# A change to a kernel

A Trainium2 kernel in Tile for eight cores. Each change is traced through the code before it is run; then its result is given, and at the end why.

## The inputs

From the reference program:

~~~python
kernel_name = 'mk_seq_preln_d1_jaxref_r8_5135a7'
~~~

The reference program's inputs, by name, type and shape, before any split over the cores:

~~~text
L0_attn_x: bfloat16 [32, 256, 128]
L0_attn_Wq: bfloat16 [128, 1024]
L0_attn_bq: bfloat16 [1024]
L0_attn_Wk: bfloat16 [128, 1024]
L0_attn_bk: bfloat16 [1024]
L0_attn_Wv: bfloat16 [128, 1024]
L0_attn_bv: bfloat16 [1024]
L0_attn_Wo: bfloat16 [1024, 128]
L0_attn_bo: bfloat16 [128]
L0_ffn_w_gate: bfloat16 [352, 128]
L0_ffn_w_up: bfloat16 [352, 128]
L0_ffn_w_down: bfloat16 [128, 352]
~~~

## The kernel

This version passes the check below.

~~~python
import contextlib
from concourse import bass, mybir
from concourse.kernels.custom_comms.operand import get_peer_info
from concourse.libnrt import PhysicalAddress
from concourse.replica_groups import logical_to_physical_core_id
F32 = mybir.dt.float32
BF = mybir.dt.bfloat16
FP16 = mybir.dt.float16
U16 = mybir.dt.uint16
ALU = mybir.AluOpType
ACTF = mybir.ActivationFunctionType
AX = mybir.AxisListType
OFF = 1.0 / 16.0
EPS = 1e-5
NB = 4
WS = 16.0
D = 128
HD = 1024
I = 352
NBLK_I = I // 16
NSEND = 8
JS = I // 8
FW = 2 * JS + 48
WR = 112
LEAD = 9000.0
GROUPS = [(0, 0, 2), (1, 0, 2), (2, 0, 2), (3, 0, 1), (3, 1, 1)]
LAT = {"PE": 0, "DVE": 127, "ACT": 120, "POOL": 110, "SP": 0, "DMA": 0, "NET": 0, "NOP": 0}
XLAT = 195
WINDOW = 200
LOAD = {"PE": 0, "DVE": 1.0, "ACT": 0.2, "POOL": 0, "SP": 0, "DMA": 0, "NET": 0, "NOP": 0}
class Plan:
    def __init__(self):
        self.ops, self.writers, self.lead, self.vlead = [], {}, 0.0, None
    def op(self, alts, r=(), w=(), alloc=None, free=(), at=0, mode=0):
        k = len(self.ops)
        lead = self.lead if self.vlead is None or alts[0][0] == "PE" else self.vlead
        deps = sorted({d for key in r for d in self.writers[key]})
        for key in w:
            self.writers.setdefault(key, []).append(k)
        self.ops.append(dict(alts=alts, deps=deps, alloc=alloc, free=free, at=at, lead=lead, w=w, mode=mode))
        return k
    def priorities(self):
        ops = self.ops
        n = len(ops)
        tail = [0.0] * n
        for k in reversed(range(n)):
            o = ops[k]
            a = o["alts"][0]
            tail[k] += a[1]
            for d in o["deps"]:
                e = ops[d]["alts"][0][0]
                tail[d] = max(tail[d], tail[k] + (LAT[e] if e == a[0] else XLAT))
        return [tail[k] + ops[k]["lead"] for k in range(n)]
    def schedule(self, nbanks, prio):
        ops = self.ops
        n = len(ops)
        lat = lambda a, b: LAT[a] if a == b else XLAT
        succ = [[] for _ in range(n)]
        for k, o in enumerate(ops):
            for d in o["deps"]:
                succ[d].append(k)
        left = [len(o["deps"]) for o in ops]
        pool = {k for k in range(n) if left[k] == 0}
        clock, banks, owner, order = {}, [0.0] * nbanks, {}, []
        self.busy = {}
        while pool:
            cand = []
            for k in pool:
                o = ops[k]
                t0 = o["at"]
                if o["alloc"]:
                    free = [x for x in banks if x is not None]
                    if not free:
                        continue
                    t0 = max(t0, min(free))
                pick = None
                for eng, dur, fn, *cond in o["alts"]:
                    if cond and (ops[cond[0][0]]["alt"] != 0) != cond[0][1]:
                        continue
                    t = max(t0, clock.get(eng, 0))
                    for d in o["deps"]:
                        t = max(t, ops[d]["end"] + lat(ops[d]["eng"], eng))
                    if eng == "PE":
                        dur = dur * (0.43 if t < 17000 else 0.53 if t < 38000 else 0.65)
                    cost = t + dur * (1 + LOAD[eng])
                    if pick is None or cost < pick[5]:
                        pick = (t, k, eng, t + dur, fn, cost)
                cand.append(pick)
            first = min(cand)
            best = min((c for c in cand if c[2] == first[2] and c[0] <= first[0] + WINDOW), key=lambda c: -prio[c[1]])
            t, k, eng, end, fn, _ = best
            o = ops[k]
            pool.discard(k)
            if o["alloc"]:
                i = min((x, i) for i, x in enumerate(banks) if x is not None)[1]
                banks[i] = None
                owner[o["alloc"]] = i
                o["bank"] = i
            o["end"], o["eng"], o["fn"], o["t0"] = end, eng, fn, t
            o["alt"] = [a[2] for a in o["alts"]].index(fn)
            self.busy[eng] = self.busy.get(eng, 0) + end - t
            if eng != "NOP":
                clock[eng] = end
            for key in o["free"]:
                banks[owner[key]] = end + XLAT
            order.append((t, len(order), k))
            for j in succ[k]:
                left[j] -= 1
                if left[j] == 0:
                    pool.add(j)
        assert len(order) == n
        return max(clock.values()), [(k, ops[k]["fn"], ops[k].get("bank")) for _, _, k in sorted(order)]
KCH = [(0, 128), (128, 128), (256, 96)]
def input_shard_spec():
    return {
        "L0_attn_x": (("core_a", "core_b", "hbm"), None, None),
        "L0_ffn_w_down": (("core_a", "core_b", "hbm"), None),
    }
def kernel(tc, ins, outs):
    nc = tc.nc
    with contextlib.ExitStack() as stack:
        cp = stack.enter_context(tc.tile_pool(name="const", bufs=1))
        banks = [
            stack.enter_context(tc.tile_pool(name="ps%d" % i, bufs=1, space=bass.MemoryType.PSUM)) for i in range(8)
        ]
        every = [cp.tile([128, 7, 2 * D], BF, name="every%d" % b) for b in range(NB)]
        wall = cp.tile([128, 8, FW], FP16, name="wall")
        cc = stack.enter_context(
            tc.collective(
                replica_groups=[list(range(8))], shared_outs=[e[:] for e in every] + [wall[:]], sems=NB + 1
            )
        )
        stack.enter_context(tc.manual_schedule())
        body(tc, ins, outs, cp, banks, every, wall, cc)
def body(tc, ins, outs, cp, banks, every, wall, cc):
    nc = tc.nc
    out = outs[0]
    x_in = ins["L0_attn_x"]
    P = Plan()
    op = P.op
    T = {}
    def sb(key, shape, dt=F32):
        T[key] = cp.tile(shape, dt, name=key)
        return T[key]
    def shared(key, shape, dt=F32):
        return T[key] if key in T else sb(key, shape, dt)
    sil = cp.tile([128, 1], F32, name="sil")
    nc.vector.memset(sil[:], 0.0)
    nc.scalar.activation(sil[:], sil[:], ACTF.Silu)
    wz = cp.tile([128, 512], BF, name="wz")
    nc.vector.memset(wz[:], 0.0)
    brow = cp.tile([128, 3, HD], BF, name="brow")
    for j in range(2):
        nc.vector.memset(brow[:, j, :], 0.0)
    for hf in range(2):
        nc.scalar.copy(brow[:, 2, hf * 512 : hf * 512 + 512], wz[:])
    orow = cp.tile([128, 128], BF, name="orow")
    nc.vector.memset(orow[:], 0.0)
    nc.vector.memset(orow[0:1, :], 1.0 / (128 * OFF))
    ident = cp.tile([128, 128], F32, name="ident")
    nc.gpsimd.memset(ident[:], 0.0)
    nc.gpsimd.affine_select(
        out=ident[:], in_=ident[:], compare_op=ALU.not_equal, fill=1.0, base=0,
        pattern=[[-1, 128]], channel_multiplier=1,
    )
    cmat = cp.tile([128, 128], BF, name="cmat")
    nc.vector.tensor_scalar(out=cmat[:], in0=ident[:], scalar1=-1.0 / 128, scalar2=None, op0=ALU.add)
    identb = cp.tile([128, 128], BF, name="identb")
    nc.vector.tensor_copy(identb[:], ident[:])
    identh = cp.tile([128, 128], FP16, name="identh")
    nc.vector.tensor_copy(identh[:], ident[:])
    mhalf = cp.tile([128, 16], F32, name="mhalf")
    nc.gpsimd.memset(mhalf[:], -0.5)
    x_sb = cp.tile([128, NB, 2, D], BF, name="x_sb")
    wk = cp.tile([D, HD], BF, name="wk")
    wv = cp.tile([D, HD], BF, name="wv")
    wq = cp.tile([D, HD], BF, name="wq")
    wo = cp.tile([128, 8, D], BF, name="wo")
    bo1 = cp.tile([128, D], BF, name="bo1")
    nc.gpsimd.memset(bo1[:], 0.0)
    nmb = cp.tile([128, NB * 2], F32, name="nmb")
    wl = cp.tile([128, I], BF, name="wl")
    wsend = cp.tile([128, FW], FP16, name="wsend")
    nc.gpsimd.memset(wl[:], 0.0)
    nc.gpsimd.memset(wsend[:], 0.0)
    xr = x_in.rearrange("b (p t) d -> p b t d", p=128)
    nc.sync.dma_start(out=x_sb[:], in_=xr)
    nc.scalar.dma_start(out=wk[:], in_=ins["L0_attn_Wk"][:, :])
    nc.sync.dma_start(out=brow[0:1, 0, :], in_=ins["L0_attn_bk"][None, :])
    nc.scalar.dma_start(out=wv[:], in_=ins["L0_attn_Wv"][:, :])
    nc.sync.dma_start(out=brow[0:1, 1, :], in_=ins["L0_attn_bv"][None, :])
    nc.sync.dma_start(out=wq[:], in_=ins["L0_attn_Wq"][:, :])
    nc.sync.dma_start(out=wo[:], in_=ins["L0_attn_Wo"].rearrange("(c p) o -> p c o", p=128))
    nc.sync.dma_start(out=brow[0:1, 2, :], in_=ins["L0_attn_bq"][None, :])
    nc.sync.dma_start(out=bo1[0:1, :], in_=ins["L0_attn_bo"][None, :])
    nc.sync.dma_start(out=wl[96:WR, :], in_=ins["L0_ffn_w_down"][:, :])
    pid = nc.sync.partition_id()
    for j, n in enumerate(("w_gate", "w_up")):
        w = ins["L0_ffn_" + n].rearrange("(b r k) d -> r k b d", r=8, k=2)
        for k in range(2):
            p0 = (2 * j + k) * NBLK_I
            nc.sync.dma_start(
                out=wl[p0 : p0 + NBLK_I, 0:D], in_=w[bass.ds(pid, 1), k, :, :].rearrange("r b d -> (r b) d")
            )
    def pe(cycles, fn, r, w, alloc=None, shape=None, dt=F32, free=(), mode=0):
        def run(i):
            if alloc:
                T[alloc] = banks[i].tile(shape, dt, name="bank")
            fn()
        op([("PE", cycles, run)], r, w, alloc=alloc, free=free, mode=mode)
    def claim(key, shape, r, w):
        def run(i):
            T[key] = banks[i].tile(shape, F32, name="bank")
        op([("PE", 0, run)], r, w, alloc=key)
    def act(dur, fn, r, w, free=()):
        op([("ACT", dur, lambda i: fn())], r, w, free=free)
    def dve(dur, fn, r, w, free=()):
        op([("DVE", dur, lambda i: fn())], r, w, free=free)
    def pool(dur, fn, r, w, free=()):
        op([("POOL", dur, lambda i: fn())], r, w, free=free)
    def evac(n, out, key, r, w, free=(), scale=None, engines="AD"):
        def on_act(i):
            o, p = out()
            if scale is None:
                nc.scalar.copy(o, p)
            else:
                nc.scalar.mul(o, p, scale)
        def on_dve(i):
            o, p = out()
            if scale is None:
                nc.vector.tensor_copy(o, p)
            else:
                nc.vector.tensor_scalar(out=o, in0=p, scalar1=scale, scalar2=None, op0=ALU.mult)
        alts = []
        if "A" in engines:
            alts.append(("ACT", 50 + 0.835 * n, on_act))
        if "D" in engines:
            alts.append(("DVE", 69 + 1.045 * n, on_dve))
        op(alts, r, w, free=free)
    def skip(i):
        return None
    def split_lo(n, view, hi, lo, t32, r, hkey, lkey, bank, scale=None):
        def on_act(i):
            if scale is None:
                nc.scalar.copy(t32, view())
            else:
                nc.scalar.mul(t32, view(), scale)
        def direct(i):
            if scale is None:
                nc.vector.tensor_tensor(out=lo, in0=view(), in1=hi, op=ALU.subtract)
            else:
                nc.vector.scalar_tensor_tensor(
                    out=lo, in0=view(), scalar=scale, in1=hi, op0=ALU.mult, op1=ALU.subtract
                )
        k = op([("NOP", 0, skip), ("ACT", 50 + 0.835 * n, on_act)], r, (lkey + "32",))
        op(
            [("DVE", 69 + 1.045 * n, direct, (k, False)), ("NOP", 0, skip, (k, True))],
            tuple(r) + (hkey, lkey + "32"), (lkey + "d",), free=(bank,),
        )
        op(
            [
                ("NOP", 0, skip, (k, False)),
                (
                    "POOL", 45 + 2.1 * n,
                    lambda i: nc.gpsimd.tensor_tensor(out=lo, in0=t32, in1=hi, op=ALU.subtract), (k, True),
                ),
            ], (hkey, lkey + "d"), (lkey,),
        )
    def tt(n, out, in0, in1, alu, r, w, ddur=None, engines="PD"):
        pdur, ddur = 55 + 2.2 * n, ddur or 69 + 1.045 * n
        on = lambda e: (lambda i: e.tensor_tensor(out=out, in0=in0, in1=in1, op=alu))
        alts = []
        if "D" in engines:
            alts.append(("DVE", ddur, on(nc.vector)))
        if "P" in engines:
            alts.append(("POOL", pdur, on(nc.gpsimd)))
        op(alts, r, w)
    for key, at in (
        ("x", 2500), ("wk", 3400), ("bk", 3400), ("wv", 4200), ("bv", 4200), ("wq", 5000), ("wo", 6400),
        ("bq", 6450), ("bo", 6500), ("wf", 11000), ("cm", 2200),
    ):
        op([("NOP", 0, lambda i: None)], w=(key,), at=at)
    def warm():
        w = T["warm"]
        for _ in range(8):
            nc.tensor.matmul(w[:], wz[:, 0:128], wz[:], start=True, stop=True)
    pe(4096, warm, (), ("warm",), alloc="warm", shape=[128, 512], free=("warm",))
    mv1 = cp.tile([128, NB * 2, 2], F32, name="mv1")
    wkh = cp.tile([D, HD], FP16, name="wkh")
    wkl = cp.tile([D, HD], FP16, name="wkl")
    wvc = cp.tile([D, HD], F32, name="wvc")
    wqT = cp.tile([128, 8, D], F32, name="wqT")
    wqh = cp.tile([128, 8, D], FP16, name="wqh")
    wql = cp.tile([128, 8, D], FP16, name="wql")
    def prep_wk(hf):
        sl = slice(hf * 512, hf * 512 + 512)
        k = "pwk%d" % hf
        def mm():
            nc.tensor.matmul(T[k][:], cmat[:], wk[:, sl], start=True, stop=False)
            nc.tensor.matmul(T[k][:], orow[:], brow[:, 0, sl], start=False, stop=True)
        pe(1024, mm, ("wk", "bk", "cm"), (k,), alloc=k, shape=[128, 512])
        evac(512, lambda: (wkh[:, sl], T[k][:]), k, (k,), ("wkh%d" % hf,), scale=WS)
        dve(
            602,
            lambda: nc.vector.scalar_tensor_tensor(
                out=wkl[:, sl], in0=T[k][:], scalar=WS, in1=wkh[:, sl], op0=ALU.mult, op1=ALU.subtract
            ),
            (k, "wkh%d" % hf), ("wkl%d" % hf,), free=(k,),
        )
    def prep_wv(hf):
        sl = slice(hf * 512, hf * 512 + 512)
        k = "pwv%d" % hf
        def mm():
            nc.tensor.matmul(T[k][:], cmat[:], wv[:, sl], start=True, stop=False)
            nc.tensor.matmul(T[k][:], orow[:], brow[:, 1, sl], start=False, stop=True)
        pe(1024, mm, ("wv", "bv", "cm"), (k,), alloc=k, shape=[128, 512])
        evac(512, lambda: (wvc[:, sl], T[k][:]), k, (k,), ("wvc%d" % hf,), free=(k,))
    def prep_wq():
        def half(hf):
            hs = slice(hf * 4, hf * 4 + 4)
            k = "pwq%d" % hf
            def mm():
                for c in range(4):
                    for a in range(2):
                        h = 4 * (hf * 2 + c // 2) + 2 * a + c % 2
                        o, hc = T[k][a * 64 : a * 64 + 64, c, :], slice(h * 64, h * 64 + 64)
                        nc.tensor.matmul(o, wq[:, hc], cmat[:], start=True, stop=False)
                        nc.tensor.matmul(o, brow[:, 2, hc], orow[:], start=False, stop=True)
            pe(1024, mm, ("wq", "bq", "cm"), (k,), alloc=k, shape=[128, 4, D], mode=1)
            evac(512, lambda: (wqh[:, hs, :], T[k][:]), None, (k,), ("wqh%d" % hf,))
            split_lo(
                512, lambda: T[k][:], wqh[:, hs, :], wql[:, hs, :], wqT[:, hs, :], (k,), "wqh%d" % hf, "wql%d" % hf, k
            )
        half(0)
        half(1)
    def quant_w():
        nb = NBLK_I
        mx = sb("wmx", [WR, nb])
        sc = sb("wsc", [WR, nb])
        rs = sb("wrs", [WR, nb])
        v = sb("wqv", [WR, I])
        v2 = sb("wqv2", [WR, I])
        c = sb("wqc", [WR, I])
        q = sb("wqq", [WR, I], FP16)
        blk = lambda a: a.rearrange("p (b j) -> p b j", j=16)
        src = blk(wl[0:WR, :])
        bc = lambda a, p0, p1, n: a[p0:p1, 0:n, None].broadcast_to([p1 - p0, n, 16])
        nc.gpsimd.memset(q[:], 0.0)
        dve(
            69 + 1.05 * I,
            lambda: nc.vector.tensor_reduce(out=mx[:], in_=src, axis=AX.X, op=ALU.max, apply_absolute_value=True),
            ("wf",), ("wmx",),
        )
        dve(
            94,
            lambda: nc.vector.tensor_scalar(
                out=sc[:], in0=mx[:], scalar1=1.0 / 6, scalar2=1e-12, op0=ALU.mult, op1=ALU.max
            ), ("wmx",), ("wsc",),
        )
        dve(69 + 6.25 * nb, lambda: nc.vector.reciprocal(rs[:], sc[:]), ("wsc",), ("wr0",))
        dve(
            206,
            lambda: nc.vector.tensor_scalar(
                out=rs[:], in0=rs[:], scalar1=1.0 - 2.0**-14, scalar2=None, op0=ALU.mult
            ), ("wr0",), ("wrs",),
        )
        tt(I, blk(v[:]), src, bc(rs, 0, WR, nb), ALU.mult, ("wrs", "wf"), ("wqv",))
        act(93 + 0.83 * I, lambda: nc.scalar.activation(c[:], v[:], ACTF.Abs, scale=2.0**22), ("wqv",), ("wqc",))
        dve(
            69 + 1.05 * I,
            lambda: nc.vector.scalar_tensor_tensor(
                out=v2[:], in0=c[:], scalar=1.5 * 2.0**22, in1=v[:], op0=ALU.max, op1=ALU.add
            ), ("wqc",), ("wqt",),
        )
        dve(
            69 + 1.05 * I,
            lambda: nc.vector.scalar_tensor_tensor(
                out=v[:], in0=c[:], scalar=1.5 * 2.0**22, in1=v2[:], op0=ALU.max, op1=ALU.subtract, reverse1=True
            ), ("wqt",), ("wqu",),
        )
        tt(D, blk(q[0:96, 0:D]), blk(v[0:96, 0:D]), bc(sc, 0, 96, 8), ALU.mult, ("wqu",), ("wq0",))
        tt(
            I, q[96:WR, :].rearrange("p (j b) -> p b j", j=16), blk(v[96:WR, :]), bc(sc, 96, WR, nb), ALU.mult,
            ("wqu",), ("wq1",), engines="D",
        )
        def mm():
            for ch, (c0, sz) in enumerate(KCH):
                nc.tensor.transpose(T["pwT"][0:sz, ch, :], q[:, c0 : c0 + sz], identh[0:WR, 0:WR])
        pe(340, mm, ("wq0", "wq1", "cm"), ("pwT",), alloc="pwT", shape=[128, 3, WR], dt=FP16)
        G2 = 2 * JS
        evac(G2, lambda: (wsend[:, 0:G2], T["pwT"][:, 0, 0:G2]), None, ("pwT",), ("ws0",))
        evac(
            32,
            lambda: (
                wsend[:, G2 : G2 + 32].rearrange("p (c o) -> p c o", c=2), T["pwT"][:, 0:2, 96:WR]
            ), None, ("pwT",), ("ws1",),
        )
        evac(16, lambda: (wsend[0:96, G2 + 32 : FW], T["pwT"][0:96, 2, 96:WR]), None, ("pwT",), ("ws2",))
        op([("NOP", 0, lambda i: None)], ("ws0", "ws1", "ws2"), ("wsF",), free=("pwT",))
        def go():
            n = cc.remote_dma_broadcast_einops(wall[:], wsend[:], remote_sem=cc.sems[NB], repeat="R p f -> S p R f")
            cc.wait_inc(cc.sems[NB], n, acquire=[wall[:]])
        pool(200, go, ("ws0", "ws1", "ws2"), ("wgo",))
        op([("NET", 3500, lambda i: None)], ("wgo",), ("wall",))
    wg8 = lambda j: wall[:, :, j * JS : j * JS + JS]
    wd8 = lambda c, sz: wall[0:sz, :, 2 * JS + 16 * c : 2 * JS + 16 * c + 16]
    st1 = cp.tile([128, NB * 2, 6], F32, name="st1")
    rstd1 = cp.tile([128, NB * 2], F32, name="rstd1")
    nb1 = cp.tile([128, NB * 2], F32, name="nb1")
    xs = x_sb[:].rearrange("p b t d -> p (b t) d")
    def ln1(b0, b1):
        sl = slice(b0 * 2, b1 * 2)
        n = (b1 - b0) * 2
        def stats(b):
            for i in (b * 2, b * 2 + 1):
                nc.vector.bn_stats(out=st1[:, i, :], in_=xs[:, i, :])
            for i in (b * 2, b * 2 + 1):
                nc.vector.bn_aggr(out=mv1[:, i, :], in_=st1[:, i, :])
        def moments(b):
            i0 = b * 2
            sm = sb("sm%d" % b, [128, 2])
            nbs = sb("nbs%d" % b, [128, 2])
            jk = shared("jk", [128, 2, D])
            def sums(_):
                for t in range(2):
                    nc.scalar.activation(
                        jk[:, t, :], xs[:, i0 + t, :], ACTF.Identity, accum_out=sm[:, t : t + 1]
                    )
            def means(_):
                nc.gpsimd.tensor_scalar(
                    out=nbs[:], in0=sm[:], scalar1=-(128.0**-1.5), scalar2=None, op0=ALU.mult
                )
                nc.gpsimd.tensor_scalar(
                    out=mv1[:, i0 : i0 + 2, 0], in0=sm[:], scalar1=1.0 / 128, scalar2=None, op0=ALU.mult
                )
            def squares(_):
                for t in range(2):
                    nc.scalar.activation(
                        jk[:, t, :], xs[:, i0 + t, :], ACTF.Square, bias=nbs[:, t : t + 1], scale=128.0**-0.5,
                        accum_out=mv1[:, i0 + t, 1:2],
                    )
            k = op([("DVE", 606, lambda _: stats(b)), ("ACT", 586, sums)], ("x", "rstd10"), ("sm%d" % b,))
            op([("NOP", 0, skip, (k, False)), ("POOL", 354, means, (k, True))], ("sm%d" % b,), ("nbs%d" % b,))
            op(
                [("NOP", 0, skip, (k, False)), ("ACT", 772, squares, (k, True))], ("nbs%d" % b,), ("mv1%d" % b0,)
            )
        for b in range(b0, b1):
            if b == 0:
                dve(606, lambda: stats(0), ("x",), ("mv10",))
            else:
                moments(b)
        def rs():
            nc.gpsimd.tensor_scalar(out=rstd1[:, sl], in0=mv1[:, sl, 1], scalar1=EPS, scalar2=None, op0=ALU.add)
            nc.gpsimd.tensor_tensor(out=rstd1[:, sl], in0=rstd1[:, sl], in1=mhalf[:, sl], op=ALU.pow)
        pool(630 + 160 * n, rs, ("mv1%d" % b0,), ("rstd1%d" % b0,))
        def nb():
            nc.gpsimd.tensor_tensor(out=nb1[:, sl], in0=nmb[:, sl], in1=rstd1[:, sl], op=ALU.mult)
            nc.gpsimd.tensor_scalar(out=nb1[:, sl], in0=nb1[:, sl], scalar1=OFF, scalar2=None, op0=ALU.add)
        op(
            [
                (
                    e, c,
                    lambda i, n=n: n.tensor_scalar(
                        out=nmb[:, sl], in0=mv1[:, sl, 0], scalar1=-1.0, scalar2=None, op0=ALU.mult
                    ),
                )
                for e, c, n in (("POOL", 182, nc.gpsimd),)
            ], ("mv1%d" % b0, "rstd1%d" % b0), ["nmb%d" % b for b in range(b0, b1)],
        )
        if b0:
            pool(440, nb, ["nmb%d" % b for b in range(b0, b1)], ["nb%d" % b for b in range(b0, b1)])
    def pre(b):
        B = str(b)
        xt = sb("xt" + B, [128, 2, D])
        xh = sb("xh" + B, [128, 2, D], FP16)
        xl = sb("xl" + B, [128, 2, D], FP16)
        xT = sb("xT" + B, [128, 4, D], FP16)
        gh = sb("gh" + B, [128, D], FP16)
        gl = sb("gl" + B, [128, D], FP16)
        if b == 0:
            for t in range(2):
                dve(
                    256,
                    lambda t=t: nc.vector.tensor_scalar(
                        out=xt[:, t, :], in0=x_sb[:, b, t, :], scalar1=mv1[:, t, 0:1], scalar2=rstd1[:, t : t + 1],
                        op0=ALU.subtract, op1=ALU.mult,
                    ), ("rstd10",), ("xt0",),
                )
            dve(
                202,
                lambda: nc.vector.tensor_scalar(out=xh[:], in0=xt[:], scalar1=OFF, scalar2=None, op0=ALU.add),
                ("xt0",), ("xh0",),
            )
            dve(
                337,
                lambda: nc.vector.scalar_tensor_tensor(
                    out=xl[:], in0=xt[:], scalar=OFF, in1=xh[:], op0=ALU.add, op1=ALU.subtract
                ), ("xh0",), ("xl0",),
            )
        else:
            for t in range(2):
                i = b * 2 + t
                def on_act(_, t=t, i=i):
                    nc.scalar.activation(
                        xt[:, t, :], x_sb[:, b, t, :], ACTF.Identity, bias=nb1[:, i : i + 1], scale=rstd1[:, i : i + 1]
                    )
                def on_dve(_, t=t, i=i):
                    nc.vector.tensor_scalar(
                        out=xt[:, t, :], in0=x_sb[:, b, t, :], scalar1=rstd1[:, i : i + 1], scalar2=nb1[:, i : i + 1],
                        op0=ALU.mult, op1=ALU.add,
                    )
                op([("ACT", 387, on_act), ("DVE", 256, on_dve)], ("nb" + B,), ("xt" + B,))
            op(
                [
                    ("DVE", 202, lambda _: nc.vector.tensor_copy(xh[:], xt[:])),
                    ("POOL", 336, lambda _: nc.gpsimd.tensor_copy(xh[:], xt[:])),
                    ("ACT", 306, lambda _: nc.scalar.copy(xh[:], xt[:])),
                ], ("xt" + B,), ("xh" + B,),
            )
            tt(256, xl[:], xt[:], xh[:], ALU.subtract, ("xt" + B, "xh" + B), ("xl" + B,))
        def gram():
            n = 0
            for a, c in ((xh, xh), (xh, xl), (xl, xh)):
                for t in range(2):
                    nc.tensor.matmul(T["pG" + B][:], a[:, t, :], c[:, t, :], start=(n == 0), stop=(n == 5))
                    n += 1
        pe(768, gram, ("xh" + B, "xl" + B), ("pG" + B,), alloc="pG" + B, shape=[128, D])
        evac(128, lambda: (gh[:], T["pG" + B][:]), None, ("pG" + B,), ("gh" + B,))
        dve(
            202, lambda: nc.vector.tensor_tensor(out=gl[:], in0=T["pG" + B][:], in1=gh[:], op=ALU.subtract),
            ("pG" + B, "gh" + B), ("gl" + B,), free=("pG" + B,),
        )
        def tr():
            for t in range(2):
                nc.tensor.transpose(T["pX" + B][:, t, :], xh[:, t, :], identh[:])
                nc.tensor.transpose(T["pX" + B][:, 2 + t, :], xl[:, t, :], identh[:])
        pe(512, tr, ("xh" + B, "xl" + B, "cm"), ("pX" + B,), alloc="pX" + B, shape=[128, 4, D], dt=FP16)
        evac(512, lambda: (xT[:], T["pX" + B][:]), None, ("pX" + B,), ("xT" + B,), free=("pX" + B,))
    def attn(b):
        B = str(b)
        gh, gl = T["gh" + B], T["gl" + B]
        u = [sb("u%d_" % hf + B, [128, 512]) for hf in range(2)]
        zh = [sb("zh%d_" % hf + B, [128, 4, D], FP16) for hf in range(2)]
        zl = [sb("zl%d_" % hf + B, [128, 4, D], FP16) for hf in range(2)]
        z = [sb("z%d_" % hf + B, [128, 4, D]) for hf in range(2)]
        kv32 = sb("kv32" + B, [128, 8, 64])
        kvh = sb("kvh" + B, [128, 8, 64], FP16)
        kvl = sb("kvl" + B, [128, 8, 64], FP16)
        mh = sb("mh" + B, [128, D + 1], FP16)
        m32 = sb("m32" + B, [128, D])
        msum = sb("msum" + B, [128, 1])
        nrm = sb("nrm" + B, [128, 1])
        ml = sb("ml" + B, [128, D], FP16)
        def stU(hf):
            k = "pU%d_" % hf + B
            sl = slice(hf * 512, hf * 512 + 512)
            def mm():
                nc.tensor.matmul(T[k][:], gh[:], wkh[:, sl], start=True, stop=False)
                nc.tensor.matmul(T[k][:], gh[:], wkl[:, sl], start=False, stop=False)
                nc.tensor.matmul(T[k][:], gl[:], wkh[:, sl], start=False, stop=True)
            pe(1536, mm, ("gh" + B, "gl" + B, "wkh%d" % hf, "wkl%d" % hf), (k,), alloc=k, shape=[128, 512])
            evac(512, lambda: (u[hf][:], T[k][:]), None, (k,), ("u%d_" % hf + B,), free=(k,), scale=1.0 / WS)
        kK = "pK" + B
        def stK(hf):
            def mm():
                for i in range(8):
                    h = hf * 8 + i
                    r = (h // 2 % 2) * 64
                    nc.tensor.matmul(
                        T[kK][r : r + 64, h // 4 * 2 + h % 2, :], u[hf][:, i * 64 : i * 64 + 64], wvc[:, h * 64 : h * 64 + 64],
                        start=True, stop=True,
                    )
            r = ("u%d_" % hf + B, "wvc%d" % hf)
            if hf == 0:
                pe(1024, mm, r, (kK + "0",), alloc=kK, shape=[128, 8, 64], mode=1)
            else:
                pe(1024, mm, r + (kK + "0",), (kK,), mode=1)
        def stZ():
            k0, k1 = "pZ0" + B, "pZ1" + B
            claim(k0, [128, 4, D], ("kvh" + B,), (k0 + "a",))
            def mm():
                zp = (T[k0], T[k1])
                for i in range(4):
                    for n, (kv, wt) in enumerate(((kvh, wqh), (kvh, wql), (kvl, wqh))):
                        for a in range(2):
                            for r in range(2):
                                j = 2 * i + a
                                rr = slice(r * 64, r * 64 + 64)
                                nc.tensor.matmul(
                                    zp[r][a * 64 : a * 64 + 64, i, :], kv[rr, j, :], wt[rr, j, :],
                                    start=(n == 0), stop=(n == 2),
                                )
            pe(
                1536, mm, ("kvh" + B, "kvl" + B, k0 + "a", "wqh0", "wqh1", "wql0", "wql1"), (k0, k1), alloc=k1,
                shape=[128, 4, D], mode=2,
            )
            for hf, k in ((0, k0), (1, k1)):
                H = "%d_" % hf + B
                evac(512, lambda hf=hf, k=k: (zh[hf][:], T[k][:]), None, (k,), ("zh" + H,))
                split_lo(
                    512, lambda k=k: T[k][:], zh[hf][:], zl[hf][:], z[hf][:], (k,), "zh" + H, "zl" + H, k
                )
        def stM(hf):
            k = "pM" + B
            def mm():
                if hf == 0:
                    nc.tensor.matmul(T[k][:], orow[:], bo1[:], start=True, stop=False)
                for i in range(4):
                    nc.tensor.matmul(T[k][:], zh[hf][:, i, :], wo[:, 2 * i + hf, :], start=False, stop=False)
                    nc.tensor.matmul(
                        T[k][:], zl[hf][:, i, :], wo[:, 2 * i + hf, :], start=False, stop=(hf * 4 + i == 7)
                    )
            r = ("zh%d_" % hf + B, "zl%d_" % hf + B, "wo")
            if hf == 0:
                r = r + ("bo",)
                pe(1152, mm, r, (k + "0",), alloc=k, shape=[128, D])
            else:
                pe(1024, mm, r + (k + "0",), (k,))
        stU(0)
        stU(1)
        stK(0)
        stK(1)
        evac(512, lambda: (kvh[:], T[kK][:]), None, (kK,), ("kvh" + B,), scale=0.125)
        split_lo(
            512, lambda: T[kK][:], kvh[:], kvl[:], kv32[:], (kK,), "kvh" + B, "kvl" + B, kK, scale=0.125
        )
        stZ()
        stM(0)
        stM(1)
        act(
            251, lambda: nc.scalar.activation(m32[:], T["pM" + B][:], ACTF.Identity, accum_out=msum[:]),
            ("pM" + B,), ("m32" + B,), free=("pM" + B,),
        )
        def means(e):
            def run(i):
                e.tensor_scalar(out=nrm[:], in0=msum[:], scalar1=-1.0 / 128, scalar2=None, op0=ALU.mult)
                e.tensor_scalar(out=mh[:, D : D + 1], in0=msum[:], scalar1=1.0 / 128, scalar2=None, op0=ALU.mult)
            return run
        op([("DVE", 130, means(nc.vector)), ("POOL", 352, means(nc.gpsimd))], ("m32" + B,), ("nrm" + B,))
        op(
            [
                (
                    "ACT", 293,
                    lambda i: nc.scalar.activation(mh[:, 0:D], m32[:], ACTF.Identity, bias=nrm[:]),
                ),
                (
                    "DVE", 196,
                    lambda i: nc.vector.tensor_scalar(
                        out=mh[:, 0:D], in0=m32[:], scalar1=nrm[:], scalar2=None, op0=ALU.add
                    ),
                ),
            ], ("nrm" + B,), ("mh" + B,),
        )
        dve(
            263,
            lambda: nc.vector.scalar_tensor_tensor(
                out=ml[:], in0=m32[:], scalar=nrm[:], in1=mh[:, 0:D], op0=ALU.add, op1=ALU.subtract
            ), ("mh" + B,), ("ml" + B,),
        )
    orr = out.rearrange("(r b) (p t) d -> b p r (t d)", r=8, p=128)
    def ffn(g, b, t0, nt):
        B, G = str(b), "_%d" % g
        ts = slice(t0, t0 + nt)
        xT, mh, ml = T["xT" + B], T["mh" + B], T["ml" + B]
        W = nt * D
        kA = "pA" + G
        xc = sb("xc" + G, [128, nt, D])
        sq = shared("sq", [128, D])
        ss = sb("ss" + G, [128, nt])
        m2 = sb("m2" + G, [128, nt])
        def mmA():
            for t in range(nt):
                o = T[kA][:, t, :]
                nc.tensor.matmul(o, xT[:, t0 + t, :], mh[:], start=True, stop=False)
                o = T[kA][:, t, 0:D]
                nc.tensor.matmul(o, identb[:], x_sb[:, b, t0 + t, :], start=False, stop=False)
                nc.tensor.matmul(o, xT[:, 2 + t0 + t, :], mh[:, 0:D], start=False, stop=False)
                nc.tensor.matmul(o, xT[:, t0 + t, :], ml[:], start=False, stop=True)
        pe(
            514 * nt, mmA, ("xT" + B, "mh" + B, "ml" + B), (kA,), alloc=kA, shape=[128, nt, D + 1]
        )
        nm = nmb[:, b * 2 + t0 : b * 2 + t0 + nt]
        def center(t):
            def on_act(i):
                nc.scalar.activation(xc[:, t, :], T[kA][:, t, 0:D], ACTF.Identity, bias=nm[:, t : t + 1])
            def on_dve(i):
                nc.vector.tensor_scalar(
                    out=xc[:, t, :], in0=T[kA][:, t, 0:D], scalar1=nm[:, t : t + 1], scalar2=None, op0=ALU.add
                )
            op([("ACT", 251, on_act), ("DVE", 258, on_dve)], (kA, "nmb" + B), ("xc" + G, "xc%d" % t + G))
            act(
                293, lambda: nc.scalar.activation(sq[:], xc[:, t, :], ACTF.Square, accum_out=ss[:, t : t + 1]),
                ("xc%d" % t + G,), ("ss" + G,),
            )
        for t in range(nt):
            center(t)
        def m2_act(i):
            for t in range(nt):
                nc.scalar.activation(
                    m2[:, t : t + 1], T[kA][:, t, D : D + 1], ACTF.Identity, bias=mv1[:, b * 2 + t0 + t, 0:1]
                )
        op(
            [
                ("DVE", 75, lambda i: nc.vector.tensor_tensor(out=m2[:], in0=T[kA][:, :, D], in1=nm, op=ALU.subtract)),
                ("ACT", 145 * nt, m2_act),
            ], (kA, "nmb" + B), ("m2" + G,),
        )
        op([("NOP", 0, lambda i: None)], ("xc" + G, "m2" + G), ("fA" + G,), free=(kA,))
        rstd2 = sb("rstd2" + G, [128, nt])
        def rst():
            nc.gpsimd.tensor_scalar(
                out=rstd2[:], in0=ss[:], scalar1=36.0 / 128, scalar2=36 * EPS, op0=ALU.mult, op1=ALU.add
            )
            nc.gpsimd.tensor_tensor(out=rstd2[:], in0=rstd2[:], in1=mhalf[:, 0:nt], op=ALU.pow)
        pool(630 + 160 * nt, rst, ("ss" + G,), ("rstd2" + G,))
        nb = nt * 8
        f4 = lambda a: a[:].rearrange("p t (b j) -> p (t b) j", j=16)
        fb = lambda a: a[:].rearrange("p t b -> p (t b)")
        bb = lambda a: fb(a)[:, :, None].broadcast_to([128, nb, 16])
        mx = sb("mx" + G, [128, nt, 8])
        dve(
            69 + 1.05 * W,
            lambda: nc.vector.tensor_reduce(out=fb(mx), in_=f4(xc), axis=AX.X, op=ALU.max, apply_absolute_value=True),
            ("xc" + G,), ("mx" + G,),
        )
        rbc = rstd2[:, :, None].broadcast_to([128, nt, 8])
        sc = sb("sc" + G, [128, nt, 8])
        r0 = sb("r0" + G, [128, nt, 8])
        rs = sb("rs" + G, [128, nt, 8])
        if nt == 1:
            dve(
                133,
                lambda: nc.vector.tensor_scalar(
                    out=sc[:, 0, :], in0=mx[:, 0, :], scalar1=rstd2[:], scalar2=1e-12, op0=ALU.mult, op1=ALU.max
                ), ("mx" + G, "rstd2" + G), ("sc" + G,),
            )
        else:
            dve(
                85, lambda: nc.vector.tensor_tensor(out=sc[:], in0=mx[:], in1=rbc, op=ALU.mult),
                ("mx" + G, "rstd2" + G), ("s0" + G,),
            )
            dve(
                77, lambda: nc.vector.tensor_scalar(out=sc[:], in0=sc[:], scalar1=1e-12, scalar2=None, op0=ALU.max),
                ("s0" + G,), ("sc" + G,),
            )
        dve(69 + 6.25 * nb, lambda: nc.vector.reciprocal(r0[:], sc[:]), ("sc" + G,), ("r0" + G,))
        dve(
            85,
            lambda: nc.vector.scalar_tensor_tensor(
                out=rs[:], in0=r0[:], scalar=6.0, in1=rbc, op0=ALU.mult, op1=ALU.mult
            ), ("r0" + G,), ("rs" + G,),
        )
        xn = sb("xn" + G, [128, nt, D])
        tt(W, f4(xn), f4(xc), bb(rs), ALU.mult, ("rs" + G,), ("xn" + G,))
        c_ = sb("c_" + G, [128, nt, D])
        act(93 + 0.83 * W, lambda: nc.scalar.activation(c_[:], xn[:], ACTF.Abs, scale=2.0**22), ("xn" + G,), ("c_" + G,))
        t1 = xn
        t2 = t1
        big = 1.5 * 2.0**22
        def pool_round(alu, first, second):
            def run(i):
                nc.gpsimd.tensor_scalar(out=c_[:], in0=c_[:], scalar1=big, scalar2=None, op0=ALU.max)
                nc.gpsimd.tensor_tensor(out=t1[:], in0=first[:], in1=second[:], op=alu)
            return run
        op(
            [
                (
                    "DVE", 69 + 1.05 * W,
                    lambda i: nc.vector.scalar_tensor_tensor(
                        out=t1[:], in0=c_[:], scalar=big, in1=xn[:], op0=ALU.max, op1=ALU.add
                    ),
                ),
                ("POOL", 215 + 4.6 * W, pool_round(ALU.add, xn, c_)),
            ], ("c_" + G,), ("t1" + G,),
        )
        op(
            [
                (
                    "DVE", 69 + 1.05 * W,
                    lambda i: nc.vector.scalar_tensor_tensor(
                        out=t2[:], in0=c_[:], scalar=big, in1=t1[:], op0=ALU.max, op1=ALU.subtract, reverse1=True
                    ),
                ),
                ("POOL", 215 + 4.6 * W, pool_round(ALU.subtract, t1, c_)),
            ], ("t1" + G,), ("t2" + G,),
        )
        xq = sb("xq" + G, [128, nt, D], FP16)
        tt(W, f4(xq), f4(t2), bb(sc), ALU.mult, ("t2" + G,), ("xq" + G,))
        def mmT():
            for t in range(nt):
                nc.tensor.transpose(T["pQ" + G][:, t, :], xq[:, t, :], identh[:])
        pe(128 * nt, mmT, ("xq" + G,), ("pQ" + G,), alloc="pQ" + G, shape=[128, nt, D], dt=FP16)
        xqT = sb("xqT" + G, [128, nt, D], FP16)
        evac(W, lambda: (xqT[:], T["pQ" + G][:]), None, ("pQ" + G,), ("xqT" + G,), free=("pQ" + G,))
        h = sb("h" + G, [128, nt, I])
        def gate_up(t):
            kg, ku, ks = "pg%d" % t + G, "pu%d" % t + G, "sg%d" % t + G
            pe(
                352, lambda: nc.tensor.matmul(
                    T[kg][:].rearrange("p (r j) -> p r j", r=8), xqT[:, t, :], wg8(0), start=True, stop=True
                ),
                ("xqT" + G, "wall"), (kg,), alloc=kg, shape=[128, I],
            )
            pe(
                352, lambda: nc.tensor.matmul(
                    T[ku][:].rearrange("p (r j) -> p r j", r=8), xqT[:, t, :], wg8(1), start=True, stop=True
                ),
                ("xqT" + G, "wall"), (ku,), alloc=ku, shape=[128, I],
            )
            sg = sb(ks, [128, I])
            act(344, lambda: nc.scalar.activation(sg[:], T[kg][:], ACTF.Silu), (kg,), (ks,), free=(kg,))
            ub = h[:, t, :]
            k = op([("NOP", 0, skip), ("ACT", 344, lambda i: nc.scalar.copy(ub, T[ku][:]))], (ku,), ("e" + ku,))
            op(
                [
                    (
                        "DVE", 435,
                        lambda i: nc.vector.tensor_tensor(out=h[:, t, :], in0=sg[:], in1=T[ku][:], op=ALU.mult),
                        (k, False),
                    ),
                    ("NOP", 0, skip, (k, True)),
                ], (ku, ks, "e" + ku), ("hd%d" % t + G,), free=(ku,),
            )
            op(
                [
                    ("NOP", 0, skip, (k, False)),
                    (
                        "POOL", 883, lambda i: nc.gpsimd.tensor_tensor(out=h[:, t, :], in0=sg[:], in1=ub, op=ALU.mult),
                        (k, True),
                    ),
                ], ("hd%d" % t + G, ks), ("h" + G,),
            )
        for t in range(nt):
            gate_up(t)
        nbi = nt * NBLK_I
        hmx = sb("hmx" + G, [128, nt, NBLK_I])
        dve(
            69 + 1.05 * nt * I,
            lambda: nc.vector.tensor_reduce(
                out=hmx[:], in_=h[:].rearrange("p t (j b) -> p t b j", j=16), axis=AX.X, op=ALU.max,
                apply_absolute_value=True,
            ), ("h" + G,), ("hmx" + G,),
        )
        hsc = sb("hsc" + G, [128, nt, NBLK_I])
        dve(
            92,
            lambda: nc.vector.tensor_scalar(
                out=hsc[:], in0=hmx[:], scalar1=2.0**14 / 6, scalar2=1e-12 * 2.0**14, op0=ALU.mult, op1=ALU.max
            ), ("hmx" + G,), ("hsc" + G,),
        )
        hrs = sb("hrs" + G, [128, nt, NBLK_I])
        dve(69 + 6.25 * nbi, lambda: nc.vector.reciprocal(hrs[:], hsc[:]), ("hsc" + G,), ("hrs" + G,))
        hsb = sb("hsb" + G, [128, nt, NBLK_I], BF)
        op(
            [
                ("DVE", 92, lambda i: nc.vector.tensor_copy(hsb[:], hsc[:])),
                ("POOL", 150, lambda i: nc.gpsimd.tensor_copy(hsb[:], hsc[:])),
                ("ACT", 130, lambda i: nc.scalar.copy(hsb[:], hsc[:])),
            ], ("hsc" + G,), ("hsb" + G,),
        )
        hv = sb("hv" + G, [128, nt, I], FP16)
        ht = hb = hv
        bc = lambda a: a[:, :, None, :].broadcast_to([128, nt, 16, NBLK_I])
        v4 = lambda a: a[:].rearrange("p t (j b) -> p t j b", j=16)
        hq = hv[:].bitcast(BF)
        for t in range(nt):
            tt(I + 15, v4(hv)[:, t], v4(h)[:, t], bc(hrs)[:, t], ALU.mult, ("hrs" + G,), ("hv" + G,), ddur=435)
        dve(
            69 + 0.26 * nt * I,
            lambda: nc.vector.tensor_scalar(
                out=ht[:].bitcast(U16), in0=hv[:].bitcast(U16), scalar1=256.0, scalar2=None, op0=ALU.add
            ), ("hv" + G,), ("ht" + G,),
        )
        dve(
            69 + 0.26 * nt * I,
            lambda: nc.vector.tensor_scalar(
                out=hb[:].bitcast(U16), in0=ht[:].bitcast(U16), scalar1=0xFE00, scalar2=None, op0=ALU.bitwise_and
            ), ("ht" + G,), ("hb" + G,),
        )
        for t in range(nt):
            tt(
                I + 15, v4(hq)[:, t], v4(hb)[:, t], bc(hsb)[:, t], ALU.mult, ("hb" + G, "hsb" + G), ("hq" + G,),
                ddur=252,
            )
        def mmH():
            for t in range(nt):
                for c, (c0, sz) in enumerate(KCH):
                    nc.tensor.transpose(T["pH" + G][0:sz, t, c, :], hq[:, t, c0 : c0 + sz], identb[:])
        pe(384 * nt, mmH, ("hq" + G,), ("pH" + G,), alloc="pH" + G, shape=[128, nt, 3, D], dt=BF)
        hT = sb("hT" + G, [128, nt, 3, D], BF)
        evac(256 * nt, lambda: (hT[:, :, 0:2, :], T["pH" + G][:, :, 0:2, :]), None, ("pH" + G,), ("hTa" + G,))
        evac(
            128 * nt, lambda: (hT[0:96, :, 2, :], T["pH" + G][0:96, :, 2, :]), None, ("pH" + G,), ("hT" + G,),
        )
        op([("NOP", 0, lambda i: None)], ("hTa" + G, "hT" + G), ("hTb" + G,), free=("pH" + G,))
        def mmD():
            for t in range(nt):
                for c, (c0, sz) in enumerate(KCH):
                    nc.tensor.matmul(
                        T["pD" + G][:, t, :].rearrange("p (r o) -> p r o", r=8), hT[0:sz, t, c, :], wd8(c, sz),
                        start=(c == 0), stop=(c == 2),
                    )
        pe(384 * nt, mmD, ("hTb" + G, "wall"), ("pD" + G,), alloc="pD" + G, shape=[128, nt, D])
        if "mine" + B not in T:
            sb("mine" + B, [128, 2, D], BF)
        mine = T["mine" + B]
        x2 = sb("x2" + G, [128, nt, D])
        tt(
            W, x2[:], xc[:], m2[:, :, None].broadcast_to([128, nt, D]), ALU.add, ("xc" + G, "m2" + G), ("x2" + G,)
        )
        dve(
            69 + 1.045 * W,
            lambda: nc.vector.tensor_tensor(out=mine[:, ts], in0=T["pD" + G][:], in1=x2[:], op=ALU.add),
            ("pD" + G, "x2" + G), ("mine" + B,), free=("pD" + G,),
        )
    def send(b):
        flat = T["mine%d" % b][:].rearrange("p t d -> p (t d)")
        def go():
            nc.scalar.dma_start(out=orr[b, :, 0, :], in_=flat)
            for arm in tc.SwitchCoreId([mybir.EngineType.Pool, mybir.EngineType.SP]):
                rank = arm.logical % 8
                if rank == 0:
                    cc.wait_entry_barrier(synchronizes=[every[b][:]])
                    cc.wait_inc(cc.sems[b], 7 * NSEND, acquire=[every[b][:]])
                    nc.sync.dma_start(out=orr[b, :, 1:8, :], in_=every[b][:])
                else:
                    phys = logical_to_physical_core_id(arm.logical - rank, arm.node_id_4)
                    peer = get_peer_info(arm.pa, PhysicalAddress.from_phys(phys, node_id=arm.pa.node_id))
                    mask, n = 0, 0
                    for e in range(16):
                        bit = 1 << ((e + 4) % 16)
                        if n < NSEND and peer.peer_dma_mask & bit:
                            mask, n = mask | bit, n + 1
                    cc.remote_dma(
                        every[b][:, rank - 1, :], flat, remote_sem=cc.sems[b],
                        pid=peer.peer_pid, routing_id=peer.peer_routing_id, dma_engine_mask=mask,
                    )
        op([("POOL", 300, lambda i: go())], ("mine%d" % b,), ())
    P.lead = (NB + 2) * LEAD
    ln1(0, 1)
    P.lead = (NB - 2) * LEAD
    ln1(1, NB)
    P.lead = (NB - 1) * LEAD
    for b in range(NB):
        P.lead = (NB - 1 - b) * LEAD
        pre(b)
    P.lead = (NB - 1) * LEAD
    prep_wk(0)
    prep_wk(1)
    prep_wv(0)
    prep_wv(1)
    prep_wq()
    quant_w()
    for b in range(NB):
        P.lead = (NB - 1 - b) * LEAD
        P.vlead = NB * LEAD
        attn(b)
        P.vlead = None
    for g, (b, t0, nt) in enumerate(GROUPS):
        P.lead = (NB - 1 - b) * LEAD
        ffn(g, b, t0, nt)
    for b in range(NB):
        P.lead = (NB - 1 - b) * LEAD
        send(b)
    for _, fn, i in P.schedule(8, P.priorities())[1]:
        fn(i)
~~~

## The check

Each version is built for the chip and then run in the instruction-level simulator with its race detector on. The run must end, and the outputs must be finite and agree with the reference within bounds. A version can fail by a data race, a semaphore race, a deadlock, NaN or inf, wrong values, a read of memory that it has not written, or a refusal by the build. The simulator fills memory that was never written with NaN and refuses most reads of bytes that still belong to an earlier tile. Tile gives a tile its slot at its first write; tiles of one tag take their slots in the order in which the code first writes them, while other ready work may be reordered; a deadlock over slots is found when the kernel is built.

## Change 1, to the kernel above

~~~diff
--- before.py
+++ after.py
@@ -166,9 +166,9 @@
     cmat = cp.tile([128, 128], BF, name="cmat")
     nc.vector.tensor_scalar(out=cmat[:], in0=ident[:], scalar1=-1.0 / 128, scalar2=None, op0=ALU.add)
     identb = cp.tile([128, 128], BF, name="identb")
-    nc.vector.tensor_copy(identb[:], ident[:])
+    nc.scalar.copy(identb[:], ident[:])
     identh = cp.tile([128, 128], FP16, name="identh")
-    nc.vector.tensor_copy(identh[:], ident[:])
+    nc.scalar.copy(identh[:], ident[:])
     mhalf = cp.tile([128, 16], F32, name="mhalf")
     nc.gpsimd.memset(mhalf[:], -0.5)
     x_sb = cp.tile([128, NB, 2, D], BF, name="x_sb")
@@ -184,7 +184,8 @@
     nc.gpsimd.memset(wl[:], 0.0)
     nc.gpsimd.memset(wsend[:], 0.0)
     xr = x_in.rearrange("b (p t) d -> p b t d", p=128)
-    nc.sync.dma_start(out=x_sb[:], in_=xr)
+    nc.sync.dma_start(out=x_sb[:, 0:1], in_=xr[:, 0:1])
+    nc.sync.dma_start(out=x_sb[:, 1:NB], in_=xr[:, 1:NB])
     nc.scalar.dma_start(out=wk[:], in_=ins["L0_attn_Wk"][:, :])
     nc.sync.dma_start(out=brow[0:1, 0, :], in_=ins["L0_attn_bk"][None, :])
     nc.scalar.dma_start(out=wv[:], in_=ins["L0_attn_Wv"][:, :])
@@ -276,7 +277,7 @@
             alts.append(("POOL", pdur, on(nc.gpsimd)))
         op(alts, r, w)
     for key, at in (
-        ("x", 2500), ("wk", 3400), ("bk", 3400), ("wv", 4200), ("bv", 4200), ("wq", 5000), ("wo", 6400),
+        ("x0", 2100), ("x", 2700), ("wk", 3400), ("bk", 3400), ("wv", 4200), ("bv", 4200), ("wq", 5000), ("wo", 6400),
         ("bq", 6450), ("bo", 6500), ("wf", 11000), ("cm", 2200),
     ):
         op([("NOP", 0, lambda i: None)], w=(key,), at=at)
@@ -446,7 +447,7 @@
             )
         for b in range(b0, b1):
             if b == 0:
-                dve(606, lambda: stats(0), ("x",), ("mv10",))
+                dve(606, lambda: stats(0), ("x0",), ("mv10",))
             else:
                 moments(b)
         def rs():
@@ -713,6 +714,18 @@
             )
             nc.gpsimd.tensor_tensor(out=rstd2[:], in0=rstd2[:], in1=mhalf[:, 0:nt], op=ALU.pow)
         pool(630 + 160 * nt, rst, ("ss" + G,), ("rstd2" + G,))
+        rt = sb("rt" + G, [128, nt])
+        op(
+            [
+                (
+                    e, c,
+                    lambda i, n=n: n.tensor_scalar(
+                        out=rt[:], in0=rstd2[:], scalar1=6e12, scalar2=None, op0=ALU.mult
+                    ),
+                )
+                for e, c, n in (("POOL", 152, nc.gpsimd), ("DVE", 62, nc.vector))
+            ], ("rstd2" + G,), ("rt" + G,),
+        )
         nb = nt * 8
         f4 = lambda a: a[:].rearrange("p t (b j) -> p (t b) j", j=16)
         fb = lambda a: a[:].rearrange("p t b -> p (t b)")
@@ -743,12 +756,18 @@
                 77, lambda: nc.vector.tensor_scalar(out=sc[:], in0=sc[:], scalar1=1e-12, scalar2=None, op0=ALU.max),
                 ("s0" + G,), ("sc" + G,),
             )
-        dve(69 + 6.25 * nb, lambda: nc.vector.reciprocal(r0[:], sc[:]), ("sc" + G,), ("r0" + G,))
+        dve(
+            77,
+            lambda: nc.vector.tensor_scalar(
+                out=r0[:], in0=mx[:], scalar1=1e-30, scalar2=1.0 / 6, op0=ALU.max, op1=ALU.mult
+            ), ("mx" + G,), ("rm" + G,),
+        )
+        dve(69 + 6.25 * nb, lambda: nc.vector.reciprocal(r0[:], r0[:]), ("rm" + G,), ("r0" + G,))
         dve(
             85,
-            lambda: nc.vector.scalar_tensor_tensor(
-                out=rs[:], in0=r0[:], scalar=6.0, in1=rbc, op0=ALU.mult, op1=ALU.mult
-            ), ("r0" + G,), ("rs" + G,),
+            lambda: nc.vector.tensor_tensor(
+                out=rs[:], in0=r0[:], in1=rt[:, :, None].broadcast_to([128, nt, 8]), op=ALU.min
+            ), ("r0" + G, "rt" + G), ("rs" + G,),
         )
         xn = sb("xn" + G, [128, nt, D])
         tt(W, f4(xn), f4(xc), bb(rs), ALU.mult, ("rs" + G,), ("xn" + G,))
~~~

### Trace

1. The diff, hunk by hunk.
   - `identb` and `identh` are copied from `ident` by ScalarE instead of VectorE.
   - The load of `x_sb` becomes two DMAs, `[:, 0:1]` and `[:, 1:NB]`.
   - Plan keys: a new `"x0"` at 2100, and `"x"` moves to 2700.
   - `stats(0)` depends on `"x0"`.
   - `ffn` gains a tile `rt` of `[128, nt]`, written from `rstd2` on POOL or DVE.
   - `r0` is now built from `mx` instead of `sc`, then inverted in place; `rs` is `min(r0, rt)`.

2. The identity copies. `ident` is F32 in SBUF, and the outputs are BF and FP16 in SBUF. ScalarE reads and writes SBUF, and 0.0 and 1.0 are exact in both types. The writes still precede every plan operation in program order, and the tile accesses carry the cross-engine wait from the `affine_select`. This closes.

3. The split load. `xr` has dimensions (p, b, t, d), so `xr[:, 0:1]` is `[128, 1, 2, 128]` and `xr[:, 1:NB]` is `[128, 3, 2, 128]`. Together they cover b = 0..3 once. Dimension 0 on the SBUF side remains the partition. `stats(0)` reads `xs[:, 0:2, :]`, which is the first DMA's data. `moments(1..3)` read indices 2..7 and list `"x"`. The plan times set emission order and no wait; the data wait comes from the access to `x_sb`. No other key is named `"x0"`: near names such as `"xt0"`, `"xT0"`, `"xh0"`, `"xl0"` and `"xc0_0"` are different keys. This closes.

4. Arithmetic of the scale. `rstd2 = (ss*36/128 + 36*EPS)^-0.5`, which is rstd/6.
   - Before: `sc = max(mx*rstd/6, 1e-12)` and `rs = 6*rstd2/sc = rstd/sc`. Unclamped this is 6/mx; clamped it is rstd*1e12.
   - After: `r0 = 1/(max(mx,1e-30)/6)`, and `rt = rstd2*6e12 = rstd*1e12`; the minimum is the same function.
   - With mx = 0, `r0` is 6e30, which is finite in fp32, and `rt` wins.
   - The last bit of `rs` can differ, so the largest element lands at 6 within an ulp and still rounds to 6.
   
   The values agree.

5. Operands. `rm` has `mx` and `r0` both `[128, nt, 8]` in SBUF with two immediates. `reciprocal` is elementwise in place. The `min` takes `rt[:, :, None]` broadcast to `[128, nt, 8]`. `rt` on POOL touches SBUF only. `rt` holds 8 bytes per partition for nt = 2. All legal.

6. Who writes each new read before it is emitted? `rt` lists `"rstd2"`; `rs` lists `"r0"` and `"rt"`; `r0` lists `"rm"`; `rm` lists `"mx"`. These close.

7. What did the removed edge carry? `sc` has a second reader: `tt(W, f4(xq), f4(t2), bb(sc), ALU.mult, ("t2" + G,), ("xq" + G,))`. It names only `"t2"`. Before, the chain `sc` → `r0` → `rs` → `xn` → `c_` → `t1` → `t2` → `xq` put the write of `sc` ahead of it. After the change `r0` lists `"rm"`, and no operation lists `"sc"` at all. The plan therefore has no edge from `sc` to `xq`. Program order is the plan's order (`for _, fn, i in P.schedule(...)`: `fn(i)`), so tile tracking can only wait for a write already emitted.

8. Can the scheduler really place `sc` late? In `priorities`, a node without successors has tail equal to its own duration: 133 for nt = 1, and 77 for the final `max` of nt = 2 (162 for its predecessor). Adding the lead, groups 3 and 4 (b = 3, lead 0) get 133. Every operation on the main DVE chain of those groups has a larger tail. For group 0 the value is about 27160, below attention vector work, which has `vlead` 36000.

9. Hand run for nt = 2, with `rstd2` ending on POOL at T.
   - `rt` costs T+152 on POOL against T+195+62*2 on DVE, so POOL takes it if idle.
   - `rs` can start on DVE at T+347. The `s0` multiply can start at T+195, but `WINDOW` is 200, so `rs` is inside the window and has higher priority. `rs` runs to T+432.
   - `s0` can then start at T+432, but `xn` on DVE at T+559 is again inside the window and wins, to about T+896. The DVE cost of `xn`, T+1233, just beats POOL's T+1245.

   The pass-over is real, not theoretical.

10. Next is the gap. `c_` on ACT runs from about T+1091 to T+1396, and `t1` on DVE may start at T+1591. From T+896 the group itself leaves about 700 ns free, and `s0` then `sc` fit if no other group has DVE work within 200 ns at each choice. `t1` → `t2` → `xq` has gaps of only 127 (`LAT["DVE"]`), inside the window, so `sc` cannot enter there. The ACT gap is thus the main slot.

11. Is the gap filled by others? During group 0, attention of later batches offers 606 ns subtractions at priority above 36000. Later, another group's hidden stage offers `hmx` at 808, two `hv` products at 435 and two `hq` products at 252. For b = 3, two groups share lead 0 and each other's operations outrank 133. All five groups need `sc` in the slot. With nt = 1, `xn` is nearly tied between DVE (T+965) and POOL (T+964); POOL would widen the slot to about 1100 ns. The full schedule of hundreds of operations cannot be completed by hand.

12. What follows if `xq` is emitted first? `sc` is a fresh tile per group with `bufs=1`, so its bytes have no earlier write: the read is of memory never written. For nt = 2, having only `s0` emitted is harmless, since it already holds `mx*rstd2` and the clamp matters only near 1e-12. PSUM allocation and frees are untouched: `pQ`, `kA` and the bank keys keep their edges. The `cc.sems` counts are also unchanged.

13. Weighing. Step 4 gives equal values and steps 2 to 6 close. The one fault is the lost plan edge from `sc` to `xq`: a leaf of the lowest priority must be picked by chance in all five groups before its reader. The ACT gap offers it a place, but a loaded VectorE can deny it. The forecast leans slightly towards a read of an unwritten `sc`, with a pass possible if every gap admits it.

Verdict before the run: it reads memory that it has not written, or goes out of bounds (chance of passing: 45 in 100).

### Result

The version read memory that it had not written, or went out of bounds.

~~~text
concourse.bass_interp.WorkerFailure: Worker process crashed during simulation: 1 (exit code 1), 2 (exit code 1), 3 (exit code 1), 4 (exit code 1), 5 (exit code 1), 6 (exit code 1), 7 (exit code 1), 8 (exit code 1)
Worker 1 raised RuntimeError: Attempt to read data for sbuf tensor sc_1_330 (id: 159) accessed memory that's uninitialized
(The other workers' errors are in this exception's `raised`, and on stderr.)
~~~

## Trying a fix

Steps 7 and 12 found this fault. The message names `sc_1_330`, the `sc` of group 1 (nt = 2). The product into `xq` lists only `"t2" + G`, and no operation lists `"sc" + G`, so the plan emitted the read before any write of that tile. The `xq` operation has to name the key again.

~~~diff
--- before.py
+++ after.py
@@ -805,5 +805,5 @@
         )
         xq = sb("xq" + G, [128, nt, D], FP16)
-        tt(W, f4(xq), f4(t2), bb(sc), ALU.mult, ("t2" + G,), ("xq" + G,))
+        tt(W, f4(xq), f4(t2), bb(sc), ALU.mult, ("t2" + G, "sc" + G), ("xq" + G,))
         def mmT():
             for t in range(nt):
~~~

With `"sc" + G` listed, both writes of `sc` precede `xq` in every group, because `"sc" + G` itself follows `"s0" + G` for nt = 2. The quantised values are unchanged up to the last bit of `rs`. The plan order changes, so PSUM banks are taken in another order; `schedule` could run out of banks, or a second missing edge could show. The other new reads all list their keys, so both risks look small. Chance of passing: 88 in 100.

The patched version passed the check.

The pass confirms that the missing edge was the fault and that no second one stood behind it in this check; the patched version was not run on a chip. The patch cures the fault and gives up only the freedom to emit `sc` after `xq`. The `rs` operation could carry the key instead, at the price of an earlier wait. Three wordings are false. "has to name the key again" is wrong, since the `xq` operation never named it before and, as said, need not be the one that does. "no operation lists" is wrong, since `("s0" + G,), ("sc" + G,)` lists the key as written; none lists it as read. "both writes" holds for nt = 2; the nt = 1 branch writes `sc` once.

## Why change 1 failed

The deciding rule comes from the code: `schedule` orders by listed keys and modelled times, and Tile orders accesses as traced, so a read emitted before its writer has nothing to wait for. Before the change the reciprocal read `sc[:]` and listed its key, and the chain from `r0` through `t2` to `xq` put the write first. A chip would be harmed: as emitted, the multiply uses whatever those SBUF bytes hold.

The trace in hindsight. The forecast was right. Step 7 decided it, with emission following the plan; only its "no operation lists `"sc"` at all" is false as worded, since the writer still lists the key as written. Step 8 is false in two numbers, because it omits `LAT["DVE"]`: the `s0` multiply has tail 85 + 127 + 77 = 289, not 162, so its value in group 0 is 27289, not about 27160. Its ordering stands: 27289 is below 36000, and even the `"mine"` operation of an nt = 1 group has a tail of 69 + 133.76 + 195 + 300, about 698, above 133. Step 9 is false, because it omits `LAT["POOL"]`: `rt` on POOL starts at T+110 and ends at T+262, still below T+319 on DVE, and `rs` can start at T+457. That is 262 after `s0` can start, outside `WINDOW`, so from the assumed idle start `s0` is emitted first and the pass-over shown there does not happen. The times in steps 10 and 11 that build on T+347 are 110 too early. Step 11's 606 ns subtractions are 69 + 1.045 * 512, about 604. Step 11's "All five groups need `sc` in the slot" and the same demand in step 13 are false for the three nt = 2 groups: as step 12 says, `s0` alone before `xq` is enough there, and `s0` is not a leaf. Steps 9 to 11 were hand schedules on an assumed idle start, and step 13 left the order open; the failing run settles that at least group 1 reads `sc` unwritten. Whether other groups of that version do is not shown; the patched version has the edge in all five.

To carry over. When a change drops a read from a hand-written dependency plan, list the remaining readers of that tile and check that each still names its writer's key or reaches it through another.
